# A change to a kernel

A Trainium2 kernel in raw Bass. Each change is traced through the code before it is run; then its result is given, and at the end why.

## The inputs

From the reference program:

~~~python
kernel_name = 'mk_lm_tower_d1_tok_ids768_r4_d7879d'
~~~

The reference program's inputs, by name, type and shape:

~~~text
x: int32 [8, 256]
L0_tok_emb_table: float32 [50257, 64]
L0_tok_spos0: float32 [3, 64]
L0_tok_spos1: float32 [3, 64]
L0_attn_gamma_in: float32 [192]
L0_attn_beta_in: float32 [192]
L0_attn_W_in: float32 [192, 768]
L0_attn_conv_w: float32 [384, 3]
L0_attn_conv_b: float32 [384]
L0_attn_x_proj_w: float32 [2, 384, 44]
L0_attn_dt_w: float32 [2, 12, 384]
L0_attn_dt_b: float32 [2, 384]
L0_attn_A_log: float32 [2, 384, 16]
L0_attn_D_skip: float32 [2, 384]
L0_attn_merge_w: float32 [2]
L0_attn_gamma_out: float32 [384]
L0_attn_beta_out: float32 [384]
L0_attn_W_out: float32 [384, 192]
L0_ffn_router_w: float32 [8, 192]
L0_ffn_probe_w: float32 [24, 192]
L0_ffn_router_emb: float32 [8, 24]
L0_ffn_fatigue: float32 [8]
L0_ffn_energy: float32 [8]
L0_ffn_w_fast1: float32 [8, 192, 768]
L0_ffn_w_slow1: float32 [8, 192, 768]
L0_ffn_h_fast1: float32 [8, 192, 768]
L0_ffn_m_gate1: float32 [8]
L0_ffn_b1: float32 [8, 768]
L0_ffn_w_fast2: float32 [8, 768, 192]
L0_ffn_w_slow2: float32 [8, 768, 192]
L0_ffn_h_fast2: float32 [8, 768, 192]
L0_ffn_m_gate2: float32 [8]
L0_ffn_b2: float32 [8, 192]
~~~

## The kernel

This version passes the check below. Parts that the changes do not touch are left out, as marked.

~~~python
import concourse.bass as bass
from concourse import mybir
from contextlib import ExitStack
FP32 = mybir.dt.float32
BF16 = mybir.dt.bfloat16
I32 = mybir.dt.int32
U32 = mybir.dt.uint32
ALU = mybir.AluOpType
ACT = mybir.ActivationFunctionType
AX = mybir.AxisListType
P = 128
BATCH, SEQ = 8, 256
TOK = BATCH * SEQ
TILES = TOK // P
SUB = 64
NPOS = 3
C = 192
KT, KC = 2, C // 2
DI = 384
DB = DI // P
NS = 16
RANK = 12
GT = 512
NG = TOK // GT
TG = GT // P
SG = GT // SEQ
PAIR = 2
UG = 2 * (NS // PAIR)
NU = NG * UG
# ... lines 30 to 35 stand in the diff
SP = 3
DR = 24
RC = E + DR + 1 + E
EPS = 1e-5
CH_CONV, CH_CB, CH_DTB, CH_ALOG, CH_D = 0, 3, 4, 6, 38
# ... lines 41 to 47 stand in the diff
GATE_W = 2 * TG * DI
SKEW, LINE = 6, 16
DTU_AT = 37856
class Steps:
    def __init__(self, eng, sem, base=0):
        self.eng, self.sem, self.base, self.n = eng, sem, base, 0
    def __call__(self, ins):
# ... lines 55 to 61 left out
def build(nc, tok, emb, spos, pos, chan, w_in, gb_in, xproj, dt_w, gb_out, w_out, merge, w_route, emb_t,
          energy, fatigue, gates12, b1, b2, wf1, ws1, hf1, wf2, ws2, hf2, gates_dram, b_rows, x_rows, y_rows, out):
    ctx = ExitStack()
    with ctx:
        def sb(name, shape, dt=FP32):
            return ctx.enter_context(nc.sbuf_tensor(name, shape, dt))
        def sem(name):
            return ctx.enter_context(nc.semaphore(name))
# ... lines 70 to 75 left out
        gb_in_sb = sb("gb_in_sb", [KC, KT, 2])
        merge_sb = sb("merge_sb", [P, 2])
        row_scale = sb("row_scale", [P, 1])
        w_route_sb = sb("w_route_sb", [KC, KT, RC])
# ... lines 80 to 82 left out
        mg_sb = sb("mg_sb", [P, 2, E])
        b2_sb = sb("b2_sb", [E, C])
# ... lines 85 to 91 left out
        before = sb("before", [P, P])
# ... lines 93 to 99 left out
        ln_in = sb("ln_in", [P, TILES, C])
        ln_flat = ln_in[:].rearrange("p a b -> p (a b)")
        resid = sb("resid", [P, TILES, C])
# ... lines 103 to 105 left out
        mv2 = sb("mv2", [P, TILES, 2])
        rs2 = sb("rs2", [P, TILES])
# ... lines 108 to 118 left out
        ARENA = 44032
        arena = sb("arena", [P, ARENA])
        used = [0]
        def cut(shape, dt=FP32, parts=P):
            n = 1
            for s in shape:
                n *= s
            words = n if dt != BF16 else n // 2
            assert used[0] + words <= ARENA, used[0]
            v = arena[0:parts, used[0]:used[0] + words]
            used[0] += words
            if dt != FP32:
                v = v.bitcast(dt)
            if len(shape) == 2:
                v = v.rearrange("p (a b) -> p a b", b=shape[1])
            if len(shape) == 3:
                v = v.rearrange("p (a b c) -> p a b c", b=shape[1], c=shape[2])
            if len(shape) == 4:
                v = v.rearrange("p (a b c d) -> p a b c d", b=shape[1], c=shape[2], d=shape[3])
            return v
        u_all = [cut([DB, GT]) for _ in range(NG)]
        y_all = [m.rearrange("p a b -> p (a b)").rearrange("p (t d) -> p t d", d=DI) for m in u_all]
        used[0] += SKEW
        temps = used[0]
        dt_all = [[cut([DB, GT]) for _ in range(2)] for _ in range(NG)]
        used[0] += LINE - SKEW
        bt = cut([TILES, 2 * NS])
        fronts = used[0]
        used[0] += SKEW
        c_bc = [None] + [cut([PAIR, GT]) for _ in range(C_BUFS - 1)]
        used[0] += LINE - SKEW
        decay = [[cut([PAIR, GT]) for _ in range(DB)] for _ in range(2)]
        state = [cut([PAIR, GT]) for _ in range(STATES)]
        x_t = [cut([TG, DI]) for _ in range(2)]
        b_diag = [cut([TG, P]) for _ in range(2)]
        dtu_t = [[ln_flat[:, TG * DI * d:TG * DI * (d + 1)].rearrange("p (t c) -> p t c", t=TG) for d in range(2)],
                 [cut([TG, DI]) for _ in range(2)]]
        used[0] = max(used[0], DTU_AT)
# ... lines 157 to 163 stand in the diff
        sz = [cut([TG, DI]) for _ in range(2)]
        gate_in = [cut([2, TG, DI]) for _ in range(2)]
        used[0] = fronts
        w_in_sb = cut([KT, 2 * DI], parts=KC)
        pos_sb = cut([2, C])
        spos_sb = cut([2, NPOS, SUB])
        w_probe = cut([C], parts=DR)
        w_x = cut([DB, P])
        dt_w_sb = cut([DI], parts=64)
        gb_out_sb = cut([2, DI])
        after_params = used[0]
# ... lines 175 to 181 left out
        mix = [cut([HT, SUB]) for _ in range(2)]
        used[0] = after_params
        lb = [cut([GT]) for _ in range(2)]
        sp_pos, sp_e, sp_w = zip(*[[cut([DB, GT]) for _ in range(3)] for _ in range(SP)])
        assert used[0] <= dtu_at, (used[0], dtu_at)
        used[0] -= 3 * DB * GT
        xn = [cut([TG, C]) for _ in range(2)]
        xn_t = [cut([KT, GT], parts=KC) for _ in range(2)]
        used[0] = 0
        slot_rows = cut([SLOTS, C])
        slot_flat = slot_rows.rearrange("p a b -> p (a b)")
        HOT_B, HOT_A = TOP * TILES * P // 2, TOP * TILES * SLOTS
        PART = TOP * TILES // 4
        hot_b = slot_flat[:, 0:HOT_B].bitcast(BF16).rearrange("p (a b) -> p a b", b=P)
        hot_a = slot_flat[:, HOT_B:HOT_B + HOT_A].bitcast(BF16).rearrange("p (a h b) -> p a h b", b=SLOTS, h=2)
        is_slot = slot_flat[:, HOT_B + HOT_A:HOT_B + 2 * HOT_A].rearrange("p (a b) -> p a b", b=SLOTS)
        w1_at = used[0]
# ... lines 199 to 206 stand in the diff
        routed = cut([TILES, RC])
        w_out_sb = cut([DB, C])
        rt = {n: cut([TILES, E]) for n in ("a", "b", "logit", "top", "hot0", "hot1", "gate", "f")}
        rt_i = cut([TILES, E], U32)
        rt_sq = cut([TILES, DR])
        tables = used[0]
        rt_1 = {n: sb("rt1_" + n, [P, TILES]) for n in ("n2", "n", "m", "r", "tp", "d", "e", "s", "g0", "g1")}
        w2_flat = w2.rearrange("p a b c -> p (a b c)")
        w1_all = w1.rearrange("p e a b -> p (e a b)")
        def y_back(g):
# ... lines 217 to 229 stand in the diff
        H_BANKS = (0, 4)
        gate_t = ln_flat[0:E, 0:TOK]
        by_et = [ln_flat[:, TOK + E * TILES * i:TOK + E * TILES * (i + 1)] for i in range(8)]
        tot, run_tot, offs, not_first = (m.rearrange("p (e t) -> p e t", e=E) for m in by_et[0:4])
        full, hots, *picked = (m.rearrange("p (t e) -> p t e", e=E) for m in by_et[4:8])
        used[0] = tables
        B2_BANKS, B2_AT = (3, 4, 5, 6, 7, 0, 1, 2), P
        where_f, slot_f, place_f = (cut([TOP, TILES]) for _ in range(3))
        where_i, slot_i, place_i = (cut([TOP, TILES], I32) for _ in range(3))
        past = cut([SLOTS, E], parts=1)
        past_n = cut([SLOTS], parts=1)
        slot_expert = cut([SLOTS], I32, parts=1)
        cnt_i, cnt_s = (cut([E], I32) for _ in range(2))
        n_slots, end_slot, base_row = (cut([E]) for _ in range(3))
        held = cut([SLOTS])
        empty = cut([SLOTS])
        empty_s = cut([SLOTS])
# ... lines 247 to 252 stand in the diff
        s_tok = sem("tokens_loaded")
        s_front = sem("front_loaded")
        s_par = sem("params_loaded")
        s_rows = [sem("rows_gathered_0"), sem("rows_gathered_1")]
        s_ln_in = sem("layer_norm_variance_ready")
        s_rstd_in = sem("layer_norm_rstd_ready")
# ... lines 259 to 296 left out
        s_gate_ld = [sem(f"gate_terms_loaded_{i}") for i in range(4)]
# ... lines 298 to 315 left out
        s_yn = sem("y_normed")
        s_yt_ps = sem("y_transposed")
        s_yt = sem("y_t_ready")
        s_o_ps = sem("out_product")
        s_xg = sem("x_g_ready")
        s_xg_ps = sem("x_g_transposed")
# ... lines 322 to 324 left out
        s_nrm = sem("norms_summed")
        s_nrm_r = sem("norms_rooted")
        s_gd = sem("gate_difference_ready")
        s_ge = sem("gate_exp_ready")
        s_gate = sem("gates_ready")
        s_gt_ps = sem("gates_transposed")
# ... lines 331 to 345 stand in the diff
        s_held = sem("held_product")
        s_src = sem("source_rows_ready")
        s_dst = sem("slot_tables_ready")
        s_gather = sem("slot_gather_done")
        s_slot_in = sem("slots_gathered")
        s_one = sem("bias_ones_ready")
# ... lines 352 to 371 left out
        def unit_of(u):
            g, r = divmod(u, UG)
            return g, r // 2, r % 2
        def alone(eng):
            eng.sem_inc(s_passed, 1)
        block = ctx.enter_context(nc.Block())
        @block.sync
        def _(sp):
            sp.dma_start(tok_sb[:], tok).then_inc(s_tok, 16)
            sp.dma_start(spos_sb.rearrange("p a b c -> p (a b c)"), spos.to_broadcast([P, 2 * NPOS * SUB])).then_inc(s_front, 16)
            sp.dma_start(pos_sb, pos).then_inc(s_front, 16)
            sp.wait_ge(s_setup_v, 1)
            loads = [(chan_sb[:], chan), (w_in_sb, w_in), (gb_in_sb[:], gb_in),
                     (dt_w_sb[0:RANK, :], dt_w[0]), (dt_w_sb[32:32 + RANK, :], dt_w[1]),
                     (merge_sb[:], merge.to_broadcast([P, 2])),
                     (gb_out_sb.rearrange("p a b -> p (a b)"), gb_out.to_broadcast([P, 2 * DI]))]
            for d in range(2):
                loads.append((row_scale[64 + NS * d:64 + NS * (d + 1), :], merge[:, d:d + 1].to_broadcast([NS, 1])))
                for at, first, n in ((32 * d, 0, RANK), (64 + NS * d, RANK, NS), (96 + NS * d, RANK + NS, NS)):
                    loads.append((w_x[:, :, at:at + n], xproj[:, d, :, first:first + n]))
            loads += [(w_route_sb[:, :, 0:E + DR], w_route), (emb_t_sb[:], emb_t[0:DR, 0:E]), (w_probe, emb_t[0:DR, E:E + C]),
                      (energy_sb[:], energy.to_broadcast([P, E])), (fatigue_sb[:], fatigue.to_broadcast([P, E])),
                      (mg_sb[:].rearrange("p a b -> p (a b)"), gates12.to_broadcast([P, 2 * E])),
                      (b2_sb[:], b2)]
            assert len(loads) == PAR_LOADS, len(loads)
            for dst, src in loads:
                sp.dma_start(dst, src).then_inc(s_par, 16)
            for g in range(NG):
                sp.wait_ge(s_gate_in, g + 1)
                sp.dma_start(gates_dram[g], gate_in[g % 2].rearrange("p a b c -> p (a b c)")).then_inc(s_gate_st[g % 2], 16)
            for g in range(NG):
                sp.wait_ge(s_lb, g + 1)
                for d in range(2):
                    sp.dma_start(c_rows[d, NS * g:NS * (g + 1), :], lb[g % 2][96 + NS * d:96 + NS * (d + 1), :]).then_inc(s_c_st[g % 2], 16)
            def load_c(u):
                g, pair, d = unit_of(u)
                first = NS * g + PAIR * pair
                sp.dma_start(c_bc[u % C_BUFS].rearrange("p n t -> p (n t)"),
                             c_rows[d, first:first + PAIR, :].rearrange("(o n) t -> o (n t)", o=1).to_broadcast([P, PAIR * GT])).then_inc(s_c_ld[u % C_BUFS], 16)
            for i in range(2):
                sp.wait_ge(s_c_st[i], 32 * NG // 2)
# ... lines 413 to 430 stand in the diff
                sp.dma_start(y_back(g), y_rows[TOP * GT * g:TOP * GT * (g + 1), :].rearrange("(t p k) c -> p t (k c)", p=P, k=TOP)).then_inc(s_back[g], 16)
            for g in range(NG):
                sp.wait_ge(s_final, g + 1)
                sp.dma_start(out[GT * g:GT * (g + 1), :].rearrange("(t p) c -> p t c", p=P), resid[:, TG * g:TG * (g + 1), :]).then_inc(s_store, 16)
            sp.wait_ge(s_store, 16 * NG)
        @block.gpsimd
        def _(pool):
            g_ = nc.gpsimd
            st = Steps(pool, p_step)
            pool.wait_ge(s_tok, 16)
            for t in range(TILES):
                g_.indirect_dma_start(out=rows[:, t, :], out_offset=None, in_=emb,
                                      in_offset=bass.IndirectOffsetOnAxis(ap=tok_sb[:, t:t + 1].bitcast(U32), axis=0)).then_inc(s_rows[t // HT], 16)
            st(g_.memset(ident[:], 0.0))
            st.wait()
            g_.affine_select(out=ident[:], in_=ident[:], compare_op=ALU.not_equal, fill=1.0, base=0,
                             pattern=[[-1, P]], channel_multiplier=1).then_inc(s_ident, 1)
            st(g_.memset(before[:], 1.0))
            st(g_.iota(iota_i[:], pattern=[[1, E]], base=0, channel_multiplier=0))
            st(g_.iota(iota_pi[:], pattern=[[1, P]], base=0, channel_multiplier=0))
            st(g_.iota(row_ii[:], pattern=[[1, TOP], [TOP * P, TILES]], base=1, channel_multiplier=TOP))
            st(g_.iota(spare_i[:], pattern=[[P, SLOTS]], base=TOP * TOK + 1, channel_multiplier=1))
            st.wait()
            g_.affine_select(out=before[:], in_=before[:], compare_op=ALU.is_ge, fill=0.0, base=-1,
# ... lines 455 to 459 left out
            for k in range(NPOS):
                o = dst if k == 0 else mix[1]
                st.then(g_.tensor_tensor(o, spos_sb[:, 1:2, k, :].to_broadcast([P, HT, SUB]),
                                         sel_w[:, half, 1, k:k + 1].to_broadcast([P, HT, SUB]), ALU.mult))
                if k:
                    ins = g_.tensor_tensor(dst, dst, mix[1], ALU.add)
# ... lines 466 to 469 left out
            for h in range(2):
                half = slice(HT * h, HT * (h + 1))
                pool.wait_ge(s_lnin, h + 1)
                g_.tensor_tensor(resid[:, half, :], resid[:, half, :], ln_in[:, half, :], ALU.add).then_inc(s_res, 1)
            pool.wait_ge(s_par, 16 * PAR_LOADS)
            for g in range(NG):
# ... lines 476 to 478 left out
                for i in range(2):
                    last = g_.tensor_tensor(gate_in[g % 2][:, i], sz[g % 2], gb_out_sb[:, i:i + 1, :].to_broadcast([P, TG, DI]), ALU.mult)
                last.then_inc(s_gate_in, 1)
            for n in range(2 * NG):
                pool.wait_ge(s_c, n + 1)
                g_.tensor_tensor(sp_pos[n % SP], sp_pos[n % SP], sp_w[n % SP], ALU.subtract).then_inc(s_rc, 1)
# ... lines 485 to 490 stand in the diff
                if blk == 0 and r in (4, 9) and g + 1 < NG:
# ... lines 492 to 545 stand in the diff
                g_.indirect_dma_start(out=y_rows, out_offset=bass.IndirectOffsetOnAxis(ap=dst_row[:, s:s + 1].bitcast(U32), axis=0),
                                      in_=slot_rows[:, s, :], in_offset=None).then_inc(s_scatter, 16)
            pool.wait_ge(s_scatter, 16 * SLOTS)
        @block.vector
        def _(dve):
            v = nc.vector
            st = Steps(dve, v_step)
# ... lines 553 to 571 left out
            def select(h):
# ... lines 573 to 576 left out
                v.tensor_tensor(sel_d[:, half], six, sel_m[:, half].unsqueeze(3).to_broadcast([P, HT, 2, NPOS]), ALU.subtract).then_inc(s_sel_d, 1)
# ... lines 578 to 592 left out
            def embed(h):
                half = slice(HT * h, HT * (h + 1))
                dve.wait_ge(s_cp, h + 1)
                st.then(v.scalar_tensor_tensor(
                    resid[:, half, :].rearrange("p (b t) c -> p b (t c)", t=2), ln_in[:, half, :].rearrange("p (b t) c -> p b (t c)", t=2),
                    float(C) ** 0.5, pos_sb.rearrange("p t c -> p (t c)").unsqueeze(1).to_broadcast([P, BATCH // 2, 2 * C]),
                    ALU.mult, ALU.add))
                moments(lambda t: resid[:, HT * h + t, :], HT * h, HT, mv, s_ln)
            def norm_twice(h):
# ... lines 602 to 605 left out
                v.tensor_tensor(mv2[:, half, 1], mv[:, half, 1], nt1[:, half], ALU.mult).then_inc(s_ln_in, 1)
                for t in range(HT * h, HT * (h + 1)):
                    last = v.tensor_scalar(ln_in[:, t, :], resid[:, t, :], mv[:, t, 0:1], rs[:, t:t + 1], ALU.subtract, ALU.mult)
# ... lines 609 to 611 left out
                newton(HT * h, HT, mv2, rs2)
            def norm_in(g):
                if g >= 2:
                    dve.wait_ge(s_xn_ps, g - 1)
                for t in range(TG):
                    i = g * TG + t
                    last = v.tensor_scalar(xn[g % 2][:, t, :], ln_in[:, i, :], rs2[:, i:i + 1], None, ALU.mult)
                last.then_inc(s_xn, 1)
            def constants():
# ... lines 621 to 632 left out
                st(v.tensor_tensor(row_hi[:], row_id[:], row_lo[:], ALU.subtract))
# ... lines 634 to 670 left out
            def correction(n):
# ... lines 672 to 674 left out
                v.scalar_tensor_tensor(w, w, -1.0, e, ALU.add, ALU.subtract).then_inc(s_c, 1)
# ... lines 676 to 685 left out
            for n in range(2 * NG):
                correction(n)
                if n == 0:
                    dve.wait_ge(s_rset, 1)
                    st.then(v.tensor_copy(gain_1[:], ps[:, 1, 0:E]))
                    v.tensor_copy(w_route_sb[:, :, E + DR + 1:RC], ps[0:KC, 1, E:(1 + KT) * E].rearrange("p (k e) -> p k e", k=KT)).then_inc(s_wr, 1)
# ... lines 692 to 699 left out
            def scan(i):
                u, blk = divmod(i, DB)
# ... lines 702 to 718 left out
            def keep_dtu_t(g, d, t):
                n = 8 * g + TG * d + t
                dve.wait_ge(s_dtu_ps, n + 1)
                v.tensor_copy(dtu_t[g % 2][d][:, t, :], ps[:, T_BANK, 0:DI]).then_inc(s_dtu_t, 1)
            for g in range(NG):
                for r in range(UG):
                    for blk in range(DB):
                        scan(IG * g + DB * r + blk)
                        if blk == 1 and g + 1 < NG and 6 <= r < 6 + 2 * TG:
                            keep_dtu_t(g + 1, *divmod(r - 6, TG))
# ... lines 729 to 733 left out
            def gate_y(g):
                dve.wait_ge(s_gate_ld[g], 16)
                for t in range(TG):
                    i = TG * g + t
                    st(v.scalar_tensor_tensor(y_all[g][:, t, :], y_all[g][:, t, :], mv[:, i, 0:1], gate_back[g][:, 0, t, :],
                                              ALU.subtract, ALU.mult))
                st.wait()
                for t in range(TG):
                    i = TG * g + t
                    last = v.scalar_tensor_tensor(y_all[g][:, t, :], y_all[g][:, t, :], rs[:, i:i + 1], gate_back[g][:, 1, t, :],
                                                  ALU.mult, ALU.add)
                last.then_inc(s_yn, 1)
            def add_layer(g):
                dve.wait_ge(s_o_ps, g + 1)
                part = resid[:, TG * g:TG * (g + 1), :]
                v.tensor_tensor(part.rearrange("p (a b) c -> p a (b c)", b=2), part.rearrange("p (a b) c -> p a (b c)", b=2),
                                ps[:, 3:5, 0:2 * C], ALU.add).then_inc(s_added, 1)
                dve.wait_ge(s_added, g + 1)
                moments(lambda t: resid[:, TG * g + t, :], TG * g, TG, mv2, s_ln2)
# ... lines 753 to 764 stand in the diff
            gate_y(0)
            keep_y(NG - 1)
            moments_y(NG - 1)
            for g in range(NG):
                if g + 1 == NG - 1:
                    dve.wait_ge(s_rstd_y, 2)
                    newton(TG * (NG - 1), TG, mv, rs)
                if g + 1 < NG:
# ... lines 773 to 780 stand in the diff
            st.wait()
            dve.sem_inc(s_nrm_r, 1)
            dve.wait_ge(s_nrm_r, 3)
            st(v.tensor_scalar(rt_1["m"][:], rt_1["n"][:], 1e-12, None, ALU.max))
            st(v.tensor_scalar(gain_r[:], gain[:], 1e-12, None, ALU.max))
            st.wait()
            st(v.reciprocal(rt_1["r"][:], rt_1["m"][:]))
            st(v.reciprocal(gain_1[:], gain_r[:]))
            st(v.tensor_scalar(rt_1["tp"][:], routed[:, :, E + DR], 0.02 / C, None, ALU.mult))
            st(v.tensor_scalar(gain_p[:], gain[:], 1.0, None, ALU.add))
            st(v.tensor_tensor(bias_e[:], energy_sb[:], fatigue_sb[:], ALU.subtract))
# ... lines 792 to 809 left out
            v.tensor_tensor(rt_1["d"][:], rt["top"][:, :, 1], rt["top"][:, :, 0], ALU.subtract).then_inc(s_gd, 1)
# ... lines 811 to 835 left out
            st.then(v.tensor_tensor(base_row, end_slot, n_slots, ALU.subtract))
            st(v.tensor_scalar(base_row, base_row, float(P), None, ALU.mult))
            st.then(v.tensor_tensor(offs, run_tot, tot, ALU.subtract))
# ... lines 839 to 841 left out
            dve.sem_inc(s_counted, 1)
# ... lines 843 to 857 left out
            for h, part in enumerate((row_hi, row_lo)):
                st(v.tensor_tensor(hot_a[:, :, h, :], is_slot, each(part[:], SLOTS), ALU.mult))
            st.wait()
            for part in range(4):
                turn = slice(PART * part, PART * (part + 1))
# ... lines 863 to 872 left out
            for i in range(2):
                last = v.memset(slot_x_t[i][KC:KC + 1, KT - 1, :], 1.0)
            last.then_inc(s_one, 1)
            for first, bank, n in ((5, 0, 3), (0, 3, 5)):
                part = resid[:, 2 * first:2 * (first + n), :].rearrange("p (a b) c -> p a (b c)", b=2)
                last = v.tensor_tensor(part, part, ps[:, bank:bank + n, B2_AT:B2_AT + 2 * C], ALU.add)
# ... lines 879 to 885 left out
            def keep(s):
                dve.wait_ge(s_o2, s + 2)
                row = slot_rows[:, bass.ds(s, 1), :].rearrange("p a c -> p (a c)") if not isinstance(s, int) else slot_rows[:, s, :]
                v.tensor_copy(row, ps[:, 3, 0:C]).then_inc(s_y, 1)
            dve.sem_inc(s_y, 1)
# ... lines 891 to 896 left out
            for g in range(NG):
# ... lines 898 to 900 left out
                if g:
                    tiles = slice(TG * g, TG * (g + 1))
                    for t in range(TG):
                        i = g * TG + t
                        st(v.scalar_tensor_tensor(resid[:, i, :], y_back(g)[:, t, 0:C], rt_1["g0"][:, i:i + 1], resid[:, i, :], ALU.mult, ALU.add))
                    dve.wait_ge(s_scaled, g)
                    st.wait()
                    v.tensor_tensor(resid[:, tiles, :], resid[:, tiles, :], y_back(g)[:, :, C:2 * C], ALU.add).then_inc(s_final, 1)
                    continue
                for k in range(TOP):
                    for t in range(TG):
                        i = g * TG + t
                        last = v.scalar_tensor_tensor(resid[:, i, :], y_back(g)[:, t, C * k:C * k + C], rt_1[f"g{k}"][:, i:i + 1],
                                                      resid[:, i, :], ALU.mult, ALU.add)
# ... lines 915 to 920 left out
        def _(act):
# ... lines 922 to 924 left out
            def rstd(t0, n, m, root, ready, k, done):
                act.wait_ge(ready, k)
                st.then(a.activation(nt2[:, t0:t0 + n], m[:, t0:t0 + n, 1], ACT.Ln, bias=eps_sb[:]))
                a.activation(root[:, t0:t0 + n], nt2[:, t0:t0 + n], ACT.Exp, scale=-0.5).then_inc(done, 1)
            act.wait_ge(s_setup_v, 1)
            def select_exp(h):
# ... lines 931 to 933 left out
                a.activation(ln_in[:, half, 0:SUB], rows[:, half], ACT.Copy).then_inc(s_cp, 1)
            def norm_roots(h):
                rstd(HT * h, HT, mv, rs, s_ln, h + 1, s_rstd)
                rstd(HT * h, HT, mv2, rs2, s_ln_in, h + 1, s_rstd_in)
# ... lines 938 to 941 left out
            def keep_xn_t(g):
# ... lines 943 to 945 left out
                for k in range(KT):
                    a.activation(xn_t[g % 2][:, k, :], ps[0:KC, k, :], ACT.Identity, scale=gb_in_sb[:, k, 0:1],
# ... lines 948 to 952 left out
            for g in range(NG):
# ... lines 954 to 957 left out
                for t in range(TG):
                    n = TG * g + t
                    act.wait_ge(s_z, n + 1)
                    a.activation(sz[g % 2][:, t, :], ps[:, 5 + n % 3, 0:DI], ACT.Silu).then_inc(s_sz, 1)
# ... lines 962 to 964 left out
            def keep_lb(g):
# ... lines 966 to 968 left out
                a.activation(lb[g % 2], ps[:, 0, :], ACT.Copy, scale=row_scale[:]).then_inc(s_lb, 1)
            def keep_bt(g):
                act.wait_ge(s_bt_ps, g + 1)
                a.activation(bt[:, TG * g:TG * (g + 1), :], ps[:, 1, 0:TG * 2 * NS].rearrange("p (t n) -> p t n", t=TG), ACT.Copy).then_inc(s_bt, 1)
            a.preload_act_table_set("natural_log_exp_and_others")
            keep_lb(0)
            for g in range(NG):
                for d in range(2):
# ... lines 977 to 994 left out
                    a.activation(sp_e[n % SP], dt, ACT.Exp, scale=-1.0).then_inc(s_e, 1)
# ... lines 996 to 1001 left out
            def keep_first_dtu_t(d):
                act.wait_ge(s_dtu_ps, TG * (d + 1))
                for t in range(TG):
                    at = DT_BANK * GT + DB * GT * d + DI * t
                    a.activation(dtu_t[0][d][:, t, :], ps[:].rearrange("p a b -> p (a b)")[:, at:at + DI], ACT.Copy).then_inc(s_dtu_t, 1)
            def scale_x(u):
# ... lines 1008 to 1011 left out
                for t in range(TG):
                    col = NS * d + PAIR * pair
                    a.activation(x_t[u % 2][:, t, :], dtu_t[g % 2][d][:, t, :], ACT.Copy, scale=bt[:, TG * g + t, col:col + 1])
                for t in range(TG):
                    col = NS * d + PAIR * pair + 1
                    last = a.activation(b_diag[u % 2][:, t, :], ident[:], ACT.Copy, scale=bt[:, TG * g + t, col:col + 1])
                last.then_inc(s_x_t, 1)
            def exps(u):
                g, pair, d = unit_of(u)
                lo, hi = (1, SEQ) if d == 0 else (0, SEQ - 1)
                for blk in range(DB):
                    if u >= 2:
                        act.wait_ge(s_scan, DB * (u - 2) + blk + 1)
                    out_a = decay[d][blk].rearrange("p n (s t) -> p n s t", t=SEQ)
                    src = dt_all[g][d][:, blk, :].rearrange("p (s t) -> p s t", t=SEQ)
                    for n in range(PAIR):
# ... lines 1028 to 1033 stand in the diff
            keep_first_dtu_t(0)
            act.wait_ge(s_dt, 2 * NG)
            for i in range(2):
                act.wait_ge(s_c_st[i], 32 * NG // 2)
            for d in range(2):
                for blk in range(DB):
                    edge = decay[d][blk].rearrange("p n (s t) -> p n s t", t=SEQ)[:, :, :, 0 if d == 0 else SEQ - 1]
                    last = a.activation(edge, zeros[:], ACT.Copy)
            last.then_inc(s_edge, 1)
            act.wait_ge(s_bt, NG)
            scale_x(0)
            keep_first_dtu_t(1)
            act.wait_ge(s_edge, 1)
            for u in range(NU):
                g, r = divmod(u, UG)
# ... lines 1049 to 1074 stand in the diff
                a.activation(x_g_t[g % 2], ps[0:KC, 5:5 + KT, :], ACT.Copy).then_inc(s_xg_t, 1)
            def keep_routed(g):
# ... lines 1077 to 1092 stand in the diff
                if g == NG - 1:
                    act.wait_ge(s_wr, 1)
                    a.activation(gain[:], gain_1[:], ACT.Sqrt).then_inc(s_nrm_r, 1)
                elif g:
                    route(g - 1)
                if g:
                    keep_routed(g - 1)
            route(NG - 1)
            keep_routed(NG - 1)
# ... lines 1102 to 1122 stand in the diff
                    act.wait_ge(s_xt_ps, s - 1)
                a.activation(x_cur[half], slot_rows[:, bass.ds(s, 1), :].rearrange("p a c -> p (a c)"), ACT.Copy).then_inc(s_xc, 1)
            def keep_x_t(s, half):
                act.wait_ge(s_xt_ps, s + 1)
                if not isinstance(s, int) or s >= 2:
                    act.wait_ge(s_h_ps, s - 1)
                a.activation(slot_x_t[half][0:KC], ps[0:KC, 2, 0:KT * P].rearrange("p (k t) -> p k t", t=P), ACT.Copy).then_inc(s_xt, 1)
            def copy_w(s, half):
                e = a.value_load(slot_expert[0:1, bass.ds(s, 1)], min_val=0, max_val=E - 1)
                act.wait_ge(s_w1, e + 1)
                if not isinstance(s, int) or s >= 2:
                    act.wait_ge(s_h_ps, s - 1)
                a.activation(w1_cur[half].rearrange("p a b -> p (a b)"), w1_all[:, bass.ds(e * (KT * H), KT * H)], ACT.Copy).then_inc(s_wc, 1)
# ... lines 1136 to 1159 left out
            for g in range(1, NG):
                act.wait_ge(s_back[g], 16)
                for t in range(TG):
                    y = y_back(g)[:, t, C:2 * C]
                    last = a.activation(y, y, ACT.Copy, scale=rt_1["g1"][:, TG * g + t:TG * g + t + 1])
                last.then_inc(s_scaled, 1)
        @block.tensor
        def _(pe):
            t_ = nc.tensor
            mm = t_.matmul
            def transpose(o, src, parts, start=True, at=0):
                return mm(o, src, ident[at:at + parts, at:at + parts], start=start, stop=True, is_transpose=True, skip_group_check=True)
            pe.wait_ge(s_ident, 1)
            pe.wait_ge(s_par, 16 * (PAR_LOADS))
            def norm_transposes(g):
                pe.wait_ge(s_xn, g + 1)
                for t in range(TG):
                    for k in range(KT):
                        last = transpose(ps[0:KC, k, P * t:P * t + P], xn[g % 2][:, t, KC * k:KC * k + KC], P)
                last.then_inc(s_xn_ps, 1)
            norm_transposes(0)
            for g in range(NG):
                x = xn_t[g % 2]
                pe.wait_ge(s_xn_t, KT * (g + 1))
                for blk in range(DB):
                    if g:
                        pe.wait_ge(s_conv, DB * (g - 1) + blk + 1)
                    for k in range(KT):
                        last = mm(ps[:, 2 + blk, :], w_in_sb[:, k, P * blk:P * blk + P], x[:, k, :], start=k == 0, stop=k == KT - 1)
# ... lines 1189 to 1191 left out
                for t in range(TG):
# ... lines 1193 to 1195 left out
                    for k in range(KT):
                        last = mm(ps[:, 5 + n % 3, 0:DI], x[:, k, P * t:P * t + P], w_in_sb[:, k, DI:2 * DI], start=k == 0, stop=k == KT - 1)
# ... lines 1198 to 1210 left out
            for k in range(KT):
                last = mm(ps[0:KC, 1, (1 + k) * E:(2 + k) * E], w_probe[:, KC * k:KC * k + KC], emb_t_sb[:], start=True, stop=True)
# ... lines 1213 to 1230 left out
            def dtu_transposes(g, d, t, at):
                for blk in range(DB):
                    c = at + P * blk
                    last = transpose(ps[:, c // GT, c % GT:c % GT + P], dtu[:, blk, P * t:P * t + P], P)
                last.then_inc(s_dtu_ps, 1)
            for d in range(2):
                pe.wait_ge(s_dtu, d + 1)
                pe.wait_ge(s_pos, DB * (2 * NG - 1 + d))
                for t in range(TG):
                    dtu_transposes(0, d, t, DT_BANK * GT + DB * GT * d + DI * t)
            def x_blocks_of(i):
                u, blk = divmod(i, DB)
                g, _, d = unit_of(u)
# ... lines 1244 to 1255 left out
            def add(i):
                g, k = divmod(i, IG)
# ... lines 1258 to 1261 left out
                for n in range(PAIR):
                    for t in range(TG):
                        c = t * DB + blk
                        first = k == 0 and n == 0 and (t == 0 or c // 4 != (c - DB) // 4)
                        last = transpose(y_ps[:, P * c:P * c + P], state[i % STATES][:, n, P * t:P * t + P], P, start=first)
# ... lines 1267 to 1278 left out
            for i in range(ITEMS + LAG):
# ... lines 1280 to 1283 left out
                if i < ITEMS and i % DB == DB - 1:
                    g, r = divmod(i // DB, UG)
                    if 2 <= r < 2 + TG:
                        skip_term(g, r - 2)
                    if g + 1 < NG and 5 <= r < 5 + 2 * TG:
                        d, t = divmod(r - 5, TG)
                        pe.wait_ge(s_dtu, 2 * (g + 1) + d + 1)
                        pe.wait_ge(s_dtu_t, 8 * (g + 1) + r - 5)
                        dtu_transposes(g + 1, d, t, T_BANK * GT)
# ... lines 1293 to 1295 left out
            def y_transposes(g):
                pe.wait_ge(s_yn, g + 1)
# ... lines 1298 to 1303 left out
            def out_product(g):
# ... lines 1305 to 1307 left out
                for t in range(TG):
                    for blk in range(DB):
                        last = mm(ps[:, 3 + t // 2, C * (t % 2):C * (t % 2) + C], y_t[g % 2][:, blk, P * t:P * t + P], w_out_sb[:, blk, :],
                                  start=blk == 0, stop=blk == DB - 1)
                last.then_inc(s_o_ps, 1)
            def route(g):
                pe.wait_ge(s_xg, g + 1)
                if g:
# ... lines 1316 to 1322 stand in the diff
                    pe.wait_ge(s_r, g)
                for t in range(TG):
                    for k in range(KT):
                        last = mm(ps[:, 7, P * t:P * t + RC], x_g_t[g % 2][:, k, P * t:P * t + P], w_route_sb[:, k, :],
                                  start=k == 0, stop=k == KT - 1)
                last.then_inc(s_r_ps, 1)
# ... lines 1329 to 1341 left out
            for part in range(4):
                for t in range(TG):
                    last = transpose(ps[0:E, 3 + part, P * t:P * t + P], rt["gate"][:, TG * part + t, :], P)
# ... lines 1345 to 1347 left out
            for i in range(TILES):
                bank = B2_BANKS[i // 2]
                mm(ps[:, bank, B2_AT + C * (i % 2):B2_AT + C * (i % 2 + 1)], gate_t[:, P * i:P * i + P], b2_sb[:], start=True, stop=True,
# ... lines 1351 to 1357 left out
            w2_all = w2.rearrange("p e a b -> p (e a b)")
            def expert_of(s):
                return t_.value_load(slot_expert[0:1, bass.ds(s, 1)], min_val=0, max_val=E - 1)
            def x_transposes(s, half):
                pe.wait_ge(s_xc, s + 1)
                for k in range(KT):
                    last = transpose(ps[0:KC, 2, P * k:P * k + P], x_cur[half][:, KC * k:KC * k + KC], P)
                last.then_inc(s_xt_ps, 1)
            def first_product(s, half):
# ... lines 1367 to 1370 left out
                for j in range(HB):
                    for k in range(KT):
                        last = mm(ps[:, H_BANKS[half] + j // 3, P * (j % 3):P * (j % 3) + P], w1_cur[half][0:KC + k, k, P * j:P * j + P],
                                  slot_x_t[half][0:KC + k, k, :], start=k == 0, stop=k == KT - 1)
                last.then_inc(s_h_ps, 1)
            def second_product(s, half, e):
                pe.wait_ge(s_w2, e + 1)
                pe.wait_ge(s_h, s + 1)
                pe.wait_ge(s_y, s + 1)
                for j in range(HB):
                    last = mm(ps[:, 3, 0:C], h_t[half][:, j, :], w2_all[:, bass.ds(e * (HB * C) + j * C, C)], start=j == 0, stop=j == HB - 1)
# ... lines 1382 to 1385 left out
            pe.sem_inc(s_o2, 1)
# ... lines 1387 to 1400 left out
def _positions():
    import numpy as np
    depth = C // 2
# ... lines 1404 to 1407 left out
    return np.ascontiguousarray(table.reshape(SEQ // P, P, C).transpose(1, 0, 2))
def kernel(**inputs):
# ... lines 1410 to 1417 left out
    chan = np.concatenate([a["attn_conv_w"], a["attn_conv_b"][:, None], a["attn_dt_b"].T,
                           a["attn_A_log"].transpose(1, 0, 2).reshape(DI, 2 * NS), a["attn_D_skip"].T], axis=1)
    arrays = {
# ... lines 1421 to 1425 left out
        "w_in": per_channel(a["attn_W_in"], KT),
        "gb_in": per_channel(np.stack([a["attn_gamma_in"], a["attn_beta_in"]], axis=1), KT),
# ... lines 1428 to 1432 left out
        "w_route": per_channel(np.concatenate([a["ffn_router_w"].T, a["ffn_probe_w"].T], axis=1), KT),
# ... lines 1434 to 1437 left out
        "b1": a["ffn_b1"].reshape(1, E, H),
        "b2": a["ffn_b2"],
        "wf1": per_expert(a["ffn_w_fast1"], KT),
        "ws1": per_expert(a["ffn_w_slow1"], KT),
        "hf1": per_expert(a["ffn_h_fast1"], KT),
        "wf2": per_expert(a["ffn_w_fast2"], HB),
        "ws2": per_expert(a["ffn_w_slow2"], HB),
        "hf2": per_expert(a["ffn_h_fast2"], HB),
# ... lines 1446 to 1448 left out
    aps = {k: nc.dram_tensor(k, m.shape, mybir.dt.from_np(m.dtype), kind="ExternalInput").ap() for k, m in arrays.items()}
    out = nc.dram_tensor("out", (TOK, C), FP32, kind="ExternalOutput").ap()
    gates_dram = nc.dram_tensor("gates_dram", (NG, P, GATE_W), FP32, kind="Internal").ap()
    b_rows = nc.dram_tensor("b_rows", (2, NG * NS, GT), FP32, kind="Internal").ap()
    x_rows = nc.dram_tensor("x_rows", (TOK, C), FP32, kind="Internal").ap()
    y_rows = nc.dram_tensor("y_rows", (TOP * TOK + SLOTS * P, C), FP32, kind="Internal").ap()
    build(nc, gates_dram=gates_dram, b_rows=b_rows, x_rows=x_rows, y_rows=y_rows, out=out, **aps)
    r = run_bass_kernel_spmd(nc, [arrays], core_ids=[0])
    return r.results[0]["out"].reshape(BATCH, SEQ, C)
~~~

## The check

Each version is built for the chip and then run in the instruction-level simulator with its race detector on. The run must end, and the outputs must be finite and agree with the reference within bounds. A version can fail by a data race, a semaphore race, a deadlock, NaN or inf, wrong values, a read of memory that it has not written, or a refusal by the build. The simulator fills memory that was never written with NaN and refuses most reads of bytes that still belong to an earlier tile.

## Change 1, to the kernel above

~~~diff
--- before.py
+++ after.py
@@ -30,6 +30,7 @@
 IG = UG * DB
 ITEMS = NG * IG
 E, H = 8, 768
+EACH = NU // E
 HB = H // P
 HT = TILES // 2
 STATES, C_BUFS = 4, 3
@@ -41,7 +42,6 @@
 CH = 40
 SHIFT = P.bit_length() - 1
 TOP = 2
-RAWS = 3
 SLOTS = (TOP * TOK - E) // P + E
 BATCHES = (0, 2, 8, 16, 24, 32, SLOTS)
 HH = H // 2
@@ -157,7 +157,7 @@
         dtu = cut([DB, GT])
         used[0] += SKEW
         c_bc[0] = cut([PAIR, GT])
-        scan_end = used[0]
+        stage1, stage2 = cut([KT, H], parts=KC), cut([HB, C])
         dtu_at = DTU_AT
         used[0] = temps
         conv = [cut([DB, GT]) for _ in range(2)]
@@ -199,8 +199,6 @@
         w1 = cut([E, KT, H], parts=KC + 1)
         w2_at = used[0]
         w2 = cut([E, HB, C])
-        raw1 = [cut([KT, H], parts=KC) for _ in range(RAWS)]
-        raw2 = [cut([HB, C]) for _ in range(RAWS)]
         slot_x_t = [cut([KT, P], parts=KC + 1) for _ in range(2)]
         x_cur = [cut([C]) for _ in range(2)]
         w1_cur = [cut([KT, H], parts=KC + 1), ln_flat[0:KC + 1, KT * H:2 * KT * H].rearrange("p (a b) -> p a b", b=H)]
@@ -217,13 +215,12 @@
             return w2_flat[:, TG * TOP * C * g:TG * TOP * C * (g + 1)].rearrange("p (t c) -> p t c", t=TG)
         LATE = E // 2
         used[0] = w1_at + LATE * KT * H
-        gate_even, gate_odd = (cut([2, TG, DI]) for _ in range(2))
+        gate_back = [None] + [cut([2, TG, DI]) for _ in range(2)]
         assert used[0] <= w2_at
         used[0] = temps
-        gate_back = [cut([2, TG, DI]), gate_odd, gate_even, gate_odd]
+        gate_back[0] = cut([2, TG, DI])
         used[0] = w2_at + LATE * HB * C
         y_t = [cut([DB, GT]) for _ in range(2)]
-        x_g = [cut([TG, C]) for _ in range(2)]
         assert used[0] <= w2_at + E * HB * C
         x_g_t = [ln_flat[0:KC, KT * GT * i:KT * GT * (i + 1)].rearrange("p (k t) -> p k t", k=KT) for i in range(2)]
         h_t = [ln_flat[:, H * i:H * (i + 1)].rearrange("p (a b) -> p a b", b=P) for i in range(2)]
@@ -247,6 +244,10 @@
         src_2 = cut([SLOTS], I32)
         src_row = cut([SLOTS], I32)
         dst_row = cut([SLOTS], I32)
+        gate_back.append(cut([2, TG, DI]))
+        x_g = [cut([TG, C]) for _ in range(NG)]
+        sum1 = nc.dram_tensor("summed_first", (E, KC, KT, H), FP32, kind="Internal").ap()
+        sum2 = nc.dram_tensor("summed_second", (E, P, HB, C), FP32, kind="Internal").ap()
         ps = ctx.enter_context(nc.psum_tensor("ps", [P, 8, 512], FP32))
         Y, X_BANK, T_BANK = 0, 3, 7
         y_ps = ps[:, Y:Y + DB, :].rearrange("p a b -> p (a b)")
@@ -331,15 +332,17 @@
         s_gt = sem("gates_t_ready")
         s_counted = sem("counts_read")
         s_acc = sem("accumulator_started")
-        s_slow = [sem(f"slow_weights_loaded_{i}") for i in range(RAWS)]
+        s_slow = sem("slow_weights_staged")
         s_slow_w = sem("slow_weights_scaled")
-        s_fast = [sem("fast_weights_added_0"), sem("fast_weights_added_1")]
-        s_hebb = [sem("hebbian_weights_added_0"), sem("hebbian_weights_added_1")]
+        s_fast = sem("fast_weights_added")
+        s_hebb = sem("hebbian_weights_added")
+        s_summed = sem("summed_weights_stored")
+        s_w_ld = [sem(f"summed_weights_loaded_{e}") for e in range(E)]
         s_w1 = sem("first_weights_ready")
         s_w2 = sem("second_weights_ready")
         s_scaled = sem("second_outputs_scaled")
         s_bias = sem("bias_row_loaded")
-        s_xs = [sem("expert_inputs_stored_0"), sem("expert_inputs_stored_1")]
+        s_xs = sem("expert_inputs_stored")
         s_hots = sem("hots_ready")
         s_cnt = sem("counts_product")
         s_place = sem("places_ready")
@@ -413,18 +416,48 @@
             load_c(0)
             sp.wait_ge(s_dt, 2 * NG)
             sp.wait_ge(s_rset, 1)
+            def stage_slow(e):
+                if e:
+                    sp.wait_ge(s_summed, 32 * e)
+                sp.dma_start(stage1, ws1[e]).then_inc(s_slow, 16)
+                sp.dma_start(stage2, ws2[e]).then_inc(s_slow, 16)
+            def store_sum(e):
+                sp.wait_ge(s_hebb, 32 * (e + 1))
+                sp.dma_start(sum1[e], stage1).then_inc(s_summed, 16)
+                sp.dma_start(sum2[e], stage2).then_inc(s_summed, 16)
             for u in range(1, NU):
                 if u >= C_BUFS:
                     sp.wait_ge(s_mul, DB * (u - C_BUFS + 1))
                 load_c(u)
+                e, r = divmod(u - 2, EACH)
+                if r == EACH - 1 and e >= 0:
+                    store_sum(e)
+                if r == 0 and e < E:
+                    stage_slow(e)
                 if u == UG + C_BUFS + 1:
                     sp.dma_start(gate_back[0].rearrange("p a b c -> p (a b c)"), gates_dram[0]).then_inc(s_gate_ld[0], 16)
+            store_sum(E - 1)
             sp.wait_ge(s_sum, ITEMS)
+            sp.wait_ge(s_summed, 32 * E)
+            def load_weights(e):
+                sp.dma_start(w1[0:KC, e], sum1[e]).then_inc(s_w_ld[e], 16)
+                sp.dma_start(w2[:, e], sum2[e]).then_inc(s_w_ld[e], 16)
+            for g in (1, 2):
+                sp.wait_ge(s_gate_ld[g], 16)
+            for e in (2, 3):
+                load_weights(e)
+            sp.wait_ge(s_yn, 1)
+            for e in (0, 1):
+                load_weights(e)
+            sp.wait_ge(s_yn, NG)
+            sp.wait_ge(s_o_ps, NG)
+            sp.wait_ge(s_xs, 16 * NG)
+            for e in range(LATE, E):
+                load_weights(e)
             for e in range(E):
-                if e >= RAWS:
-                    sp.wait_ge(s_slow_w, e - RAWS + 1)
-                sp.dma_start(raw1[e % RAWS], ws1[e]).then_inc(s_slow[e % RAWS], 16)
-                sp.dma_start(raw2[e % RAWS], ws2[e]).then_inc(s_slow[e % RAWS], 16)
+                sp.wait_ge(s_w_ld[e], 32)
+                sp.sem_inc(s_w1, 1)
+                sp.sem_inc(s_w2, 1)
             sp.wait_ge(s_o2, SLOTS + 1)
             sp.wait_ge(s_scatter, 16 * SLOTS)
             for g in range(NG):
@@ -485,6 +518,9 @@
             def times_u(g, d):
                 pool.wait_ge(s_dtu_ps, TG * (2 * g + d))
                 g_.tensor_tensor(dtu, dt_all[g][d], u_all[g], ALU.mult).then_inc(s_dtu, 1)
+            def add_weights(e, first, second, added):
+                g_.dma_start(stage1, first[e], accum_op=ALU.add).then_inc(added, 16)
+                g_.dma_start(stage2, second[e], accum_op=ALU.add).then_inc(added, 16)
             for i in range(ITEMS):
                 u, blk = divmod(i, DB)
                 g, r = divmod(u, UG)
@@ -492,54 +528,25 @@
                     times_u(g + 1, r // 9)
                 if blk == 0:
                     pool.wait_ge(s_c_ld[u % C_BUFS], 16 * (u // C_BUFS + 1))
+                e, part = divmod(i - 3 * DB, EACH * DB)
+                if part == 1 and 0 <= e < E:
+                    pool.wait_ge(s_slow_w, e + 1)
+                    add_weights(e, wf1, wf2, s_fast)
+                if part == 2 * DB + 1 and 0 <= e < E:
+                    pool.wait_ge(s_fast, 32 * (e + 1))
+                    add_weights(e, hf1, hf2, s_hebb)
                 pool.wait_ge(s_scan, i + 1)
                 g_.tensor_tensor(state[i % STATES], state[i % STATES], c_bc[u % C_BUFS], ALU.mult).then_inc(s_mul, 1)
-            def add_weights(e, first, second, added):
-                g_.dma_start(w1[0:KC, e], first[e], accum_op=ALU.add).then_inc(added[e % 2], 16)
-                g_.dma_start(w2[:, e], second[e], accum_op=ALU.add).then_inc(added[e % 2], 16)
-            def add_fast(e):
-                pool.wait_ge(s_slow_w, e + 1)
-                add_weights(e, wf1, wf2, s_fast)
-            def add_hebbian(e):
-                pool.wait_ge(s_fast[e % 2], 32 * (e // 2 + 1))
-                add_weights(e, hf1, hf2, s_hebb)
-            def weights_done(e):
-                pool.wait_ge(s_hebb[e % 2], 32 * (e // 2 + 1))
-                pool.sem_inc(s_w1, 1)
-                pool.sem_inc(s_w2, 1)
             def gather(first, end):
                 for s in range(first, end):
                     g_.indirect_dma_start(out=slot_rows[:, s, :], out_offset=None, in_=x_rows,
                                           in_offset=bass.IndirectOffsetOnAxis(ap=src_row[:, s:s + 1].bitcast(U32), axis=0)).then_inc(s_gather, 16)
-            for e in range(LATE):
-                add_fast(e)
-                if e:
-                    add_hebbian(e - 1)
-            add_hebbian(LATE - 1)
-            for e in (LATE, LATE + 1):
-                add_fast(e)
-            for e in (LATE, LATE + 1):
-                add_hebbian(e)
-            for e in range(LATE):
-                weights_done(e)
             pool.wait_ge(s_src, 1)
-            for i in range(2):
-                pool.wait_ge(s_xs[i], 16 * NG // 2)
+            pool.wait_ge(s_xs, 16 * NG)
             for b, (first, end) in enumerate(zip(BATCHES, BATCHES[1:])):
                 gather(first, end)
                 pool.wait_ge(s_gather, 16 * end)
                 pool.sem_inc(s_slot_in, end - first)
-                if b == 1:
-                    for e in (LATE + 2, LATE + 3):
-                        add_fast(e)
-                    weights_done(LATE)
-                    weights_done(LATE + 1)
-                if b == 2:
-                    for e in (LATE + 2, LATE + 3):
-                        add_hebbian(e)
-                if b == 3:
-                    for e in (LATE + 2, LATE + 3):
-                        weights_done(e)
             pool.wait_ge(s_dst, 1)
             for s in range(SLOTS):
                 pool.wait_ge(s_y, s + 2)
@@ -753,12 +760,9 @@
             def norm_x(g):
                 dve.wait_ge(s_rstd2, g + 1)
                 newton(TG * g, TG, mv2, rs2)
-                if g >= 2:
-                    dve.wait_ge(s_xg_ps, g - 1)
-                    dve.wait_ge(s_xs[g % 2], 16)
                 for t in range(TG):
                     i = TG * g + t
-                    last = v.tensor_scalar(x_g[g % 2][:, t, :], resid[:, i, :], mv2[:, i, 0:1], rs2[:, i:i + 1], ALU.subtract, ALU.mult)
+                    last = v.tensor_scalar(x_g[g][:, t, :], resid[:, i, :], mv2[:, i, 0:1], rs2[:, i:i + 1], ALU.subtract, ALU.mult)
                 last.then_inc(s_xg, 1)
             dve.wait_ge(s_rstd_y, 1)
             newton(0, TG * (NG - 1), mv, rs)
@@ -773,8 +777,7 @@
                     gate_y(g + 1)
                 add_layer(g)
                 norm_x(g)
-            for i in range(2):
-                dve.wait_ge(s_xs[i], 16 * NG // 2)
+            dve.wait_ge(s_xs, 16 * NG)
             dve.wait_ge(s_r, NG)
             dve.wait_ge(s_nrm, 1)
             st(v.tensor_reduce(rt_1["n2"][:], rt_sq, AX.X, ALU.add))
@@ -1028,6 +1031,11 @@
                         last = a.activation(out_a[:, n, :, lo:hi], src[:, :, lo:hi], ACT.Exp,
                                             scale=neg_a[:, blk, d, PAIR * pair + n:PAIR * pair + n + 1])
                     last.then_inc(s_decay, 1)
+            def scale_slow(e):
+                act.wait_ge(s_slow, 32 * (e + 1))
+                for staged, parts, row in ((stage1, KC, 0), (stage2, P, 1)):
+                    last = a.activation(staged, staged, ACT.Copy, scale=mg_sb[0:parts, row, e:e + 1])
+                last.then_inc(s_slow_w, 1)
             act.wait_ge(s_res, 2)
             act.wait_ge(s_xn, NG)
             act.wait_ge(s_xn_ps, NG)
@@ -1049,26 +1057,25 @@
                 exps(u)
                 if u + 1 < NU:
                     scale_x(u + 1)
+                if u % EACH == 3:
+                    scale_slow(u // EACH)
                 if u == UG * (NG - 1) + 4:
                     rstd(0, TG * (NG - 1), mv, rs, s_ln_y, NG - 1, s_rstd_y)
             def load_gate(g):
                 act.dma_start(gate_back[g].rearrange("p a b c -> p (a b c)"), gates_dram[g]).then_inc(s_gate_ld[g], 16)
             act.wait_ge(s_sum, ITEMS)
             act.dma_start(w_out_sb, w_out).then_inc(s_w_out, 16)
-            load_gate(1)
-            load_gate(2)
+            for g in range(1, NG):
+                load_gate(g)
             rstd(TG * (NG - 1), TG, mv, rs, s_ln_y, NG, s_rstd_y)
             def keep_y_t(g):
                 act.wait_ge(s_yt_ps, g + 1)
                 if g >= 2:
                     act.wait_ge(s_o_ps, g - 1)
                 a.activation(y_t[g % 2], ps[:, 0:DB, :], ACT.Copy).then_inc(s_yt, 1)
-                if g == 1:
-                    act.wait_ge(s_yn, g + 1)
-                    load_gate(g + 2)
             def route(g):
                 act.wait_ge(s_xg, g + 1)
-                act.dma_start(x_rows[GT * g:GT * (g + 1), :].rearrange("(t p) c -> p t c", p=P), x_g[g % 2]).then_inc(s_xs[g % 2], 16)
+                act.dma_start(x_rows[GT * g:GT * (g + 1), :].rearrange("(t p) c -> p t c", p=P), x_g[g]).then_inc(s_xs, 16)
                 act.wait_ge(s_xg_ps, g + 1)
                 if g >= 2:
                     act.wait_ge(s_r_ps, g - 1)
@@ -1077,16 +1084,10 @@
                 act.wait_ge(s_r_ps, g + 1)
                 a.activation(routed[:, TG * g:TG * (g + 1), :],
                              ps[:, 7, :].rearrange("p (t c) -> p t c", t=TG)[:, :, 0:RC], ACT.Copy).then_inc(s_r, 1)
-            def scale_slow(e):
-                act.wait_ge(s_slow[e % RAWS], 32 * (e // RAWS + 1))
-                for raw, w, parts, row in ((raw1, w1, KC, 0), (raw2, w2, P, 1)):
-                    last = a.activation(w[0:parts, e], raw[e % RAWS], ACT.Copy, scale=mg_sb[0:parts, row, e:e + 1])
-                last.then_inc(s_slow_w, 1)
             keep_y_t(0)
             for g in range(NG):
                 if g + 1 < NG:
                     keep_y_t(g + 1)
-                scale_slow(g)
                 if g == NG - 1:
                     route(g - 1)
                 rstd(TG * g, TG, mv2, rs2, s_ln2, g + 1, s_rstd2)
@@ -1102,21 +1103,16 @@
             act.dma_start(w1[KC:KC + 1, :, 1, :], b1).then_inc(s_bias, 16)
             act.wait_ge(s_yn, NG)
             act.wait_ge(s_o_ps, NG)
-            for i in range(2):
-                act.wait_ge(s_xs[i], 16 * NG // 2)
+            act.wait_ge(s_xs, 16 * NG)
             act.wait_ge(s_r, NG)
             a.activation(rt_sq, routed[:, :, E:E + DR], ACT.Square).then_inc(s_nrm, 1)
             act.wait_ge(s_nrm_r, 2)
             a.activation(rt_1["n"][:], rt_1["n2"][:], ACT.Sqrt).then_inc(s_nrm_r, 1)
-            for e in range(LATE, E - 2):
-                scale_slow(e)
             act.wait_ge(s_gd, 1)
             a.activation(rt_1["e"][:], rt_1["d"][:], ACT.Exp).then_inc(s_ge, 1)
             for part in range(4):
                 act.wait_ge(s_gt_ps, part + 1)
                 a.activation(gate_t[:, GT * part:GT * (part + 1)], ps[0:E, 3 + part, :], ACT.Copy).then_inc(s_gt, 1)
-            for e in range(E - 2, E):
-                scale_slow(e)
             def copy_x(s, half):
                 act.wait_ge(s_slot_in, s + 1)
                 if not isinstance(s, int) or s >= 2:
@@ -1316,7 +1312,7 @@
                     pe.wait_ge(s_xg_t, g)
                 for t in range(TG):
                     for k in range(KT):
-                        last = transpose(ps[0:KC, 5 + k, P * t:P * t + P], x_g[g % 2][:, t, KC * k:KC * k + KC], P)
+                        last = transpose(ps[0:KC, 5 + k, P * t:P * t + P], x_g[g][:, t, KC * k:KC * k + KC], P)
                 last.then_inc(s_xg_ps, 1)
                 pe.wait_ge(s_xg_t, g + 1)
                 if g:
~~~

### Trace

1. The diff, in order.
 - `EACH = NU // E`: NU = 4·16 = 64, so EACH = 8. `RAWS` goes.
 - `stage1` (KT·H = 1536 words, 96 partitions) and `stage2` (HB·C = 1152 words) are cut after `c_bc[0]`. `scan_end` goes.
 - `raw1`, `raw2` go, so `slot_x_t` and every later table move down 3·(1536+1152) = 8064 words.
 - `gate_back` becomes four separate buffers. Index 3 and four `x_g` buffers are cut after `dst_row`. DRAM `sum1`, `sum2` are new.
 - Semaphores: `s_slow`, `s_fast`, `s_hebb`, `s_xs` become single; `s_summed` and `s_w_ld[8]` are new.
 - SP: staging and storing inside the scan loop, then `load_weights`, then increments of `s_w1`, `s_w2`.
 - Pool: the accumulating DMAs move into the item loop.
 - DVE: `norm_x` loses its two reuse waits. Act: `scale_slow` moves into the scan. PE: reads `x_g[g]`.

2. Staging loop on SP. `divmod(u - 2, 8)`: u=1 gives e=-1, rejected by `e >= 0`. u=2 stages expert 0; u=9 stores it, u=10 stages expert 1; u=58 stages expert 7. The loop ends at u=63 with r=5, and `store_sum(E - 1)` follows. Act scales at u=3, 11, …, 59. Pool adds fast weights at i=24e+10 and hebbian at i=24e+16; for e=7 these are 178 and 184, below ITEMS = 192. All eight experts are covered.

3. Can this loop deadlock? SP at u=8e+9 waits for `s_hebb`, which Pool issues at item 24e+16, unit 8e+5; its `c_bc` load is already issued. Pool at item 24e+10 waits for `s_slow_w`. Act reaches it after `exps(8e+3)`, which needs `s_scan` up to 24e+6, and `scale_x(8e+4)`, whose buffer reuse looks back two units. Both are behind Pool's item. `load_c(8e+2)` needs `s_mul` of 24e, also behind. No cycle appears; the middle lines of `scale_x` and PE are left out.

4. Order inside one expert: slow loads raise `s_slow` by 32, Act waits for 32(e+1), Pool waits for `s_slow_w`, hebbian waits for `s_fast` 32(e+1), the store waits for `s_hebb` 32(e+1), restaging waits for `s_summed` 32e. Each wait asks for the full total of everything yet issued on its semaphore, so shared counting gives no early pass. The Trainium skill's DMA page requires the full semaphore wait between an accumulate and another access of its bytes; that is present here. Accumulation is issued from GpSimd, the engine that page allows.

5. Arena of the scan, in words: `u_all` 6144; skew to 6150; `dt_all` to 18438; line to 18448; `bt` to 18960; skew to 18966; two `c_bc` to 21014; line to 21024; `decay` to 27168; `state` to 31264; `x_t` to 34336; `b_diag` to 35360; `dtu_t[1]` to 38432. `max` with 37856 leaves 38432. `dtu` to 39968; skew to 39974; `c_bc[0]` to 40998; `stage1` is 40998–42534; `stage2` is 42534–43686, under 44032 by 346 words (1384 bytes). It fits.

6. Arena of the late phase: `slot_rows` 39·192 = 7488; `w1` to 19776; `w2` to 28992; `slot_x_t` to 29504; `x_cur` to 29888; `w1_cur[0]` to 31424; `routed` 16·41 = 656 to 32080; `w_out_sb` to 32656; eight `rt` to 33680; `rt_i` to 33808; `rt_sq` to 34192 = `tables`. Then 96+96+312+39+39+16+24+117+117 = 856 gives 35048. `gate_back[3]` is 35048–38120. `x_g` is 38120–41192, with `x_g[3]` at 40424–41192.

7. The moved tables lie over scan buffers. Does the first writer wait? `w_out_sb` (32080–32656) is over `x_t`; its DMA comes after `act.wait_ge(s_sum, ITEMS)`. PE's final additions come behind its `x_t` products, and the skill's TensorE page gives matmuls completion in program order. `gate_back[3]` lies over `b_diag` and `dtu_t[1]`, read by PE and by Act's own `scale_x`; the same wait stands before it. `gate_back[1]`, `[2]` end exactly at 19776, meeting `assert used[0] <= w2_at`.

8. Weight loads on SP: experts 2, 3 write `w1` 10560–13632 and `w2` 22080–24384, over `dt_all`, `c_bc` and `decay`, after `s_sum`. Experts 0, 1 start at 7488, over `gate_back[0]` (6150–9222), and wait for `s_yn` 1, after `gate_y(0)`. Experts 4 to 7 wait for `s_yn`, `s_o_ps` and `s_xs`, so `gate_back[1..2]` and `y_t` are free. Their source is read after `sp.wait_ge(s_summed, 32 * E)`. Closed.

9. `x_g` over the scan. `x_g[0]` to `x_g[2]` cover the end of `dtu_t[1]`, `dtu` and `c_bc[0]`, whose readers finish on the way to the last sum. But `x_g[3]` ends at 41192 while `stage1` starts at 40998: 194 words are shared on partitions 0–95. Row `t=3` occupies 41000–41192. Does `norm_x(3)` wait for the last use of `stage1`?

10. The last uses are `g_.dma_start(stage1, first[e], accum_op=ALU.add)` for the hebbian term of e=7, and `sp.dma_start(sum1[e], stage1).then_inc(s_summed, 16)`. The hebbian completion goes to `s_hebb`, waited on by SP alone. The store's completion goes to `s_summed`, also waited on by SP alone. After that wait SP raises only `s_w_ld`, which SP itself waits on, then `s_w1`, `s_w2` and later completions.

11. Could any of those reach DVE before `norm_x(3)`? SP reaches `sp.sem_inc(s_w1, 1)` only after `sp.wait_ge(s_xs, 16 * NG)`, which includes the store of `x_g[3]`, itself after its write. So that route runs the other way. `norm_x(3)` shows `dve.wait_ge(s_rstd2, g + 1)`; `add_layer` shows `s_o_ps`; the gate terms come from Act queue loads after `s_sum`. `s_sum` proves that Pool passed item 184 and issued the add, not that the add landed or that SP's store read it. Left-out lines cannot wait on the new `s_summed` or `s_w_ld` for this, and a wait there on a signal that SP raises after `sp.wait_ge(s_xs, 16 * NG)` would be circular.

12. So the DVE write of `x_g[3]` is unordered against the last store's read of `stage1` and against the last accumulate. In time the store probably ends long before, so values may well be right, but nothing in the program orders them. The removed `s_xs` and `s_xg_ps` waits in `norm_x` are harmless, since each group now has its own buffer.

13. Forecast: space, staging, weight-load order and item counts hold. The fault is the 194-word overlap of `x_g[3]` with `stage1`, whose last DMA completions only SP observes. The missing order exists on every schedule, so a race detector should report it first, at `norm_x(3)`.

Verdict before the run: it fails with a data race (chance of passing: 10 in 100).

### Result

The version failed with a data race.

~~~text
RaceCondition: Single-core race (core 0)
WRITE(arena) without proper synchronization with prior op READ(arena) that updates summed_weights_stored to 240, but this WRITE only waited on summed_weights_stored >= 224. The prior op is SDMA packets on HWDGE queue of SP (qSPDynamicHW) engines 0,1,2,3,4,5,6,7,8,9,10,11,12,13,14,15 (#132 on engine 0).
Prior Instruction I-273 :  SP DMACopy wait:S[hebbian_weights_added]>=256 out=[dt.float32@summed_first_set+1032192:[[1536, 96], [1, 1536]]] in=[dt.float32@arena_set+40998:[[44032, 96], [1, 1536]]] queue=qSPDynamicHW mode=Copy oob_is_err=True cce_op=AluOpType.bypass single_packet=False ant_dge_precooked=True  update:S[summed_weights_stored]+=16
Current Instruction I-2605 : DVE TensorScalarPtr out=[dt.float32@arena_set+40808:[[44032, 128], [1, 192]]] in=[dt.float32@resid_set+2688:[[3072, 128], [1, 192]], dt.float32@mv2_set+28:[[32, 128], [1, 1]], dt.float32@rs2_set+14:[[16, 128], [1, 1]]] op0=AluOpType.subtract reverse0=False op1=AluOpType.mult reverse1=False apply_transpose=False is_tensor_scalar_addr=False is_scalar_tensor_tensor=False is_tensor_tensor_scan=False negate_second_output=False 
~~~

## Trying a fix

Steps 9 to 12 found it. The write at 40808 is row t=2 of `x_g[3]`, ending at 41000, two words past 40998; `mv2_set+28` is tile 14. I-273 is expert 7's `stage1` store, raising `summed_weights_stored` to 240. DVE must wait for 256 before those writes.

~~~diff
--- before.py
+++ after.py
@@ -761,4 +761,6 @@
                 dve.wait_ge(s_rstd2, g + 1)
                 newton(TG * g, TG, mv2, rs2)
+                if g == NG - 1:
+                    dve.wait_ge(s_summed, 32 * E)
                 for t in range(TG):
                     i = TG * g + t
~~~

The total of 256 covers all sixteen stores. Each store of expert 7 was issued after `s_hebb` reached 256, so the same wait also orders the accumulates before DVE's writes of rows 2 and 3. The stores need nothing from DVE after the scan, so no cycle arises, and no address changes. The remaining risk is a second fault in the moved tables or the new weight loads; their printed waits and space totals appear to hold. Chance of passing: 85 in 100.

The patched version passed the check.

The run confirms that `dve.wait_ge(s_summed, 32 * E)` cures the fault; the patched version was not run on a chip. The wait stands before all four rows, though only t=2 and t=3 share words with `stage1`, and the common count makes it cover the `stage2` stores too. That gives up a little freedom for `norm_x(3)`; the staging and all four `x_g` buffers stay.

## Why change 1 failed

The issue of a DMA on SP does not show other engines that its read is finished; its completion semaphore does, as the message and the Trainium skill's page on DMA bear out. A later write of the same words by a compute engine therefore needs a wait, its own or one reached through other engines' signals, that covers that completion.

In the original kernel these staging buffers did not exist, and `x_g` lay elsewhere.

On a chip the order is equally missing. A late store would save wrong expert 7 weights, but the long work between makes damage uncertain; not run.

The trace in hindsight. Steps 9 to 11 decided it: the shared words, then the search for a wait that reaches DVE. The result confirms both, with the row t=2 reported first.

Step 8 is false in "over `dt_all`, `c_bc` and `decay`": experts 2 and 3 take words 10560 to 13632 and 22080 to 24384, while the two late `c_bc` buffers end at 21014, so only `dt_all` and `decay` lie under them. Step 11 is false in "the gate terms come from Act queue loads after `s_sum`" for `gate_back[0]`, which SP loads inside the scan loop at u=20; that is long before the expert 7 store, so it brings DVE no order for it.

Step 12 also named the last accumulate into `stage1` as unordered with the same write; no message reported that pair, and the wait in the patched version covers it through SP's wait on `s_hebb`. Step 3's absence of a cycle leaned partly on left-out lines of `scale_x` and PE; the patched version, with the same loop, ran to its end.

To carry over. When scratch for one phase and tables for a later phase are cut from the same arena, add up both layouts in words. For each overlap, find a wait, or a chain of waits that reaches the later writer, that covers the completion of the last uses of the scratch, and for a DMA not merely its issue.
